# A change to a kernel

A Trainium2 kernel in raw Bass. Each change is traced through the code before it is run; then its result is given, and at the end why.

## The reference

~~~python
import numpy as np
import jax
import jax.numpy as jnp
def _softmax(x, axis=-1):
    return jax.nn.softmax(x, axis=axis)
def _gelu(x):
    return jax.nn.gelu(x, approximate=True)
def _silu(x):
    return jax.nn.silu(x)
def _sigmoid(x):
    return jax.nn.sigmoid(x)
def _layernorm(x, axis=-1, eps=1e-5):
    m = jnp.mean(x, axis=axis, keepdims=True)
    v = jnp.var(x, axis=axis, keepdims=True)
    return (x - m) / jnp.sqrt(v + eps)
def _scatter_add(tgt, idx, src, axis=0):
    return tgt.at[idx].add(src)
def _segment_sum(src, seg, n):
    return jax.ops.segment_sum(src, seg, n)
kernel_name = 'mk_adj_resnorm_d2_adj_128_f85322'
def setup_inputs(seed: int = 0):
    np.random.seed(seed)
    _w = jnp.asarray
    def _rec_inputs():
        import jax
        import jax.numpy as jnp
        _gk = jax.random.key(seed)
        x = -0.000929 + 1 * jax.random.normal(jax.random.fold_in(_gk, 1), (8192, 128), jnp.float32)
        _a = jax.random.bernoulli(jax.random.fold_in(_gk, 2), 0.00195312, (8192, 8192))
        _a = jnp.logical_or(_a, jnp.swapaxes(_a, -1, -2))
        _a = jnp.logical_or(_a, jnp.eye(8192, dtype=bool))
        _af = _a.astype(jnp.float32)
        adj = _af
        return x, adj
    x, adj = _rec_inputs()
    def _L0_gnn_setup():
        import jax, jax.numpy as jnp
        import numpy as np
        N, EMB, HID = (8192, 128, 128)
        key = jax.random.key(seed)
        k1, k2, k3, k4, k5, k6, k7, k8 = jax.random.split(key, 8)
        inlayer = jax.random.normal(k1, (N, EMB), dtype=jnp.float32)
        inlayer2 = jax.random.normal(k2, (N, 2 * EMB), dtype=jnp.float32)
        adj_mat = jax.random.randint(k3, (N, N), 0, 2).astype(jnp.float32)
        W1 = jax.random.normal(k4, (HID, 2 * EMB), dtype=jnp.float32) / np.sqrt(2 * EMB)
        w2 = jax.random.normal(k5, (HID,), dtype=jnp.float32) / np.sqrt(HID)
        b2 = jax.random.normal(k6, (), dtype=jnp.float32) * 0.01
        w3 = jax.random.normal(k7, (HID,), dtype=jnp.float32) / np.sqrt(HID)
        b3 = jax.random.normal(k8, (), dtype=jnp.float32) * 0.01
        return {'inlayer': inlayer, 'inlayer2': inlayer2, 'adj_mat': adj_mat, 'W1': W1, 'w2': w2, 'b2': b2, 'w3': w3, 'b3': b3}
    _L0_gnn_all = _L0_gnn_setup()
    _L0_gnn_in = {k: v for k, v in _L0_gnn_all.items() if k in ('inlayer2', 'W1', 'w2', 'b2', 'w3', 'b3', )}
    del _L0_gnn_all
    def _L1_gnn_setup():
        import jax, jax.numpy as jnp
        import numpy as np
        N = 8192
        D = 128
        EDGE_P = 0.005
        key = jax.random.key(seed)
        kx, ka, kb = jax.random.split(key, 3)
        x = jax.random.normal(kx, (N, D), dtype=jnp.float32)
        adj = (jax.random.uniform(ka, (N, N)) < EDGE_P).astype(jnp.float32)
        adj = jnp.maximum(adj, jnp.eye(N, dtype=jnp.float32))
        beta = jax.random.uniform(kb, (1,), dtype=jnp.float32)
        return {'x': x, 'adj': adj, 'beta': beta}
    _L1_gnn_all = _L1_gnn_setup()
    _L1_gnn_in = {k: v for k, v in _L1_gnn_all.items() if k in ('beta', )}
    del _L1_gnn_all
    return {
        "x": x,
        "adj": adj,
        "L0_gnn_inlayer2": _L0_gnn_in["inlayer2"],
        "L0_gnn_W1": _L0_gnn_in["W1"],
        "L0_gnn_w2": _L0_gnn_in["w2"],
        "L0_gnn_b2": _L0_gnn_in["b2"],
        "L0_gnn_w3": _L0_gnn_in["w3"],
        "L0_gnn_b3": _L0_gnn_in["b3"],
        "L1_gnn_beta": _L1_gnn_in["beta"],
    }
def reference(x, adj, L0_gnn_inlayer2, L0_gnn_W1, L0_gnn_w2, L0_gnn_b2, L0_gnn_w3, L0_gnn_b3, L1_gnn_beta):
    import jax
    import jax.numpy as jnp
    def _L0_gnn_ref(inlayer, inlayer2, adj_mat, W1, w2, b2, w3, b3):
        import jax, jax.numpy as jnp
        import numpy as np
        N, EMB, HID = (8192, 128, 128)
        in_fts = jnp.einsum('ne,he->nh', inlayer2, W1)
        f1 = in_fts @ w2 + b2
        f2 = in_fts @ w3 + b3
        logits = f1[:, None] + f2[None, :]
        logits = adj_mat * logits
        bias_mat = -1000000000.0 * (1.0 - (adj_mat > 0).astype(jnp.float32))
        coefs = jax.nn.softmax(jax.nn.leaky_relu(logits, 0.01) + bias_mat, axis=1)
        vals = coefs @ inlayer
        return vals
    def _L1_gnn_ref(x, adj, beta):
        import jax, jax.numpy as jnp
        import numpy as np
        N = 8192
        D = 128
        EDGE_P = 0.005
        norm2 = jnp.linalg.norm(x, axis=1, keepdims=True)
        cos = beta[0] * (x @ x.T) / (norm2 @ norm2.T + 1e-07)
        masked = cos + (1.0 - adj) * -1000000000.0
        P = jax.nn.softmax(masked, axis=1)
        return P @ x
    x = _layernorm(x + _L0_gnn_ref(x, L0_gnn_inlayer2, adj, L0_gnn_W1, L0_gnn_w2, L0_gnn_b2, L0_gnn_w3, L0_gnn_b3), axis=-1)
    x = _layernorm(x + _L1_gnn_ref(x, adj, L1_gnn_beta), axis=-1)
    return x
_drawn_inputs = setup_inputs
def setup_inputs(seed=0):
    import zlib
    import numpy as np
    out = dict(_drawn_inputs(seed))
    spreads = {}
    factors = {}
    for name, (base, spread) in spreads.items():
        noise = np.random.default_rng([zlib.crc32(name.encode()), seed]).standard_normal(out[name].shape)
        drawn = base * np.exp(spread * noise) if base else spread * noise
        out[name] = jnp.asarray(drawn.astype(out[name].dtype))
    for name, factor in factors.items():
        out[name] = (out[name] * factor).astype(out[name].dtype)
    return out
~~~

## The kernel

This version passes the check below. Parts that the changes do not touch are left out, as marked.

~~~python
from contextlib import ExitStack
import numpy as np
import concourse.bass as bass
from concourse import mybir
F32 = mybir.dt.float32
BF16 = mybir.dt.bfloat16
F16 = mybir.dt.float16
U16 = mybir.dt.uint16
U8 = mybir.dt.uint8
ALU = mybir.AluOpType
ACT = mybir.ActivationFunctionType
AX_X = mybir.AxisListType.X
ds = bass.ds
P = 128
N = 8192
D = 128
E2 = 256
JT = N // P
BLK = 512
NB = N // BLK
TB = BLK // P
GJ = 2
NG = JT // GJ
GW = GJ * BLK
CJ = 16
NC = JT // CJ
CG = CJ // GJ
BITS = 16
WPT = P // BITS
WB = BLK // BITS
SJ = 4
NS = JT // SJ
XA = D + 1
M0 = 4 * XA
M1 = 264
ONE = 7
HI = 8
LO = HI + D
M1N = M1 - ONE
PC = 8
SLOPE = 0.01
EPS = 1e-5
COS_EPS = 1e-7
BIG = 2.0 ** 100
TINY = 2.0 ** -100
XS = 32.0
MR = 4
AHEAD = 4
E0 = 12
E1 = 7
def wait(eng, sem, value):
    if isinstance(value, int) and value <= 0:
        return
    eng.wait_ge(sem, value)
def build_program(nc, x, adj, in2, w1, w2, b2, w3, b3, beta, ident_d, powers_d, out):
# ... lines 56 to 58 left out
    adj_rows = adj.rearrange("(b p t) c -> b p t c", p=P, t=TB)
    f1_dram = nc.dram_tensor("f1_scratch", (JT, P), F32, kind="Internal").ap()
    f1_blocks = f1_dram.rearrange("(b t) p -> b (t p)", t=TB)
    xs_dram = nc.dram_tensor("x1_scratch", (N, 4 * D), F16, kind="Internal").ap()
    xs_rows = xs_dram.rearrange("(t p) d -> p t d", p=P)
    with ExitStack() as whole:
        def keep(name, shape, dtype):
            return whole.enter_context(nc.sbuf_tensor(name, shape, dtype))
# ... lines 67 to 72 left out
        with ExitStack() as first:
            def sb(name, shape, dtype):
                return first.enter_context(nc.sbuf_tensor(name, shape, dtype))
            t = dict(
# ... lines 77 to 82 left out
                words=first.enter_context(nc.psum_tensor("words", [P, 2, 512], F32)),
                s_adj=[first.enter_context(nc.semaphore(name)) for name in ("s_adj_a", "s_adj_b")],
                s_read=first.enter_context(nc.semaphore("s_read")),
                s_bits=first.enter_context(nc.semaphore("s_bits")),
# ... lines 87 to 93 left out
def load_adj(nc, sp, t, adj_rows, b, c):
    s = c % 2
    wait(sp, t["s_read"], b * NS + (c - 1))
    sp.dma_start(t["stage"][:, s * TB * SJ * P:(s + 1) * TB * SJ * P].rearrange("p (t c) -> p t c", t=TB),
                 adj_rows[b, :, :, c * SJ * P:(c + 1) * SJ * P]).then_inc(t["s_adj"][s], 16)
# ... lines 99 to 111 left out
def take_words(nc, act, t, bits, b, c):
    act.wait_ge(t["s_read"], (b * NC + c + 1) * (NS // NC))
    nc.scalar.activation(
        bits[:, ds((b * NC + c) * CJ * WB, CJ * WB)].rearrange("p (j g t) -> p j g t", t=TB, g=WPT),
        t["words"][:, c % 2, :].rearrange("p (j t g) -> p j g t", t=TB, g=WPT), ACT.Copy).then_inc(t["s_bits"], 1)
def prepare(nc, adj_rows, bits, x_rows, in2_rows, w1, w2, b2, w3, b3, beta, ident_d, powers_d, f1_dram,
            ident16, ones16, mhalf, beta_scale, beta_shift, t):
    mov, f2big, alpha, gamma = t["mov"], t["f2big"], t["alpha"], t["gamma"]
    tiny_hi, tiny_lo = t["tiny_hi"], t["tiny_lo"]
    STEPS = JT // PC
    with ExitStack() as ctx:
        def sb(name, shape, dtype):
            return ctx.enter_context(nc.sbuf_tensor(name, shape, dtype))
        def sem(name):
            return ctx.enter_context(nc.semaphore(name))
# ... lines 127 to 153 left out
        ps_v = ctx.enter_context(nc.psum_tensor("ps_v", [P, 2 * E2], F32))
        ps_c = ctx.enter_context(nc.psum_tensor("ps_c", [P, 512], F32))
        ps_f = ctx.enter_context(nc.psum_tensor("ps_f", [P, 512], F32))
        ps_m = ctx.enter_context(nc.psum_tensor("ps_m", [P, 512], F32))
        ps_s = ctx.enter_context(nc.psum_tensor("ps_s", [P, 512], F32))
# ... lines 159 to 175 left out
        s_hi = sem("s_hi")
# ... lines 177 to 181 left out
        def _(sp):
            loads = [(ident[:, :], ident_d), (powers32[:, :], powers_d), (w1_sb[:, :], w1),
                     (w_col[:, 0:1], w2.rearrange("(h o) -> h o", o=1)),
                     (w_col[:, 1:2], w3.rearrange("(h o) -> h o", o=1)),
                     (row3[:, 0:1], b2), (row3[:, 1:2], b3),
                     (row3[:, 2:3], beta.rearrange("(a b) -> a b", a=1))]
            for dst, src in loads:
                sp.dma_start(dst, src).then_inc(s_const, 16)
            for c in range(NS):
                if 2 <= c < STEPS:
                    sp.wait_ge(s_f, c + 1)
                load_adj(nc, sp, t, adj_rows, 0, c)
            for c in range(2):
                load_adj(nc, sp, t, adj_rows, 1, c)
            sp.wait_ge(s_f1sb, 1)
            sp.dma_start(f1_dram, f1t[:, :]).then_inc(s_f1out, 16)
            sp.wait_ge(s_f1out, 16)
        @block.tensor
        def _(pe):
            pe.wait_ge(s_ones, 3)
            pe.wait_ge(s_rep, 2)
            pe.wait_ge(s_const, 16 * 8)
            for w in range(2):
                mm = nc.tensor.matmul(ps_v[:, w * E2:(w + 1) * E2], w_rep[:, w, :], w1_sb[:, :], start=True, stop=True)
            mm = nc.tensor.matmul(ps_c[:, 0:3], ones32[0:1, :], row3[:, :], start=True, stop=True)
            mm.then_inc(s_v, 1)
            nc.tensor.matmul(ps_f[:, 0:1], ones32[0:1, :], ones32[0:1, 0:1], start=True, stop=True).then_inc(s_cs, 2)
            for load in range(STEPS):
                pack_load(nc, pe, t, 0, load)
            pe.wait_ge(s_mx, 1)
            nc.tensor.transpose(ps_m[0:1, 0:P], mx[:, :], ident[:, :]).then_inc(s_mrow, 1)
            pe.wait_ge(s_mx, 2)
            nc.tensor.matmul(ps_m[:, P:P + 1], ones32[0:1, :], mx_one[:, :], start=True, stop=True,
                             skip_group_check=True).then_inc(s_mrow, 1)
            pe.wait_ge(s_chain, 3)
            nc.tensor.transpose(ps_f[0:JT, 0:P], f1[:, :], ident[:, :]).then_inc(s_f1t, 1)
            for k in range(STEPS):
                pack_load(nc, pe, t, 0, NS - STEPS + k)
                pe.wait_ge(s_xin[k % 2], (k // 2 + 1) * 16)
                pe.wait_ge(s_wx, k * 2 + 2)
                for j in range(PC):
                    mm = nc.tensor.matmul(ps_s[0:1, 0:XA], ones32[:, 0:1], x_ring[:, k % 2, j, :],
                                          start=False, stop=False, skip_group_check=True)
                mm.then_inc(s_cs, 1)
        @block.gpsimd
        def _(pool):
            nc.gpsimd.memset(mhalf[:, :], -0.5)
            for k in range(STEPS):
                pool.wait_ge(s_f, k + 1)
                pool.dma_start(in2_ring[:, k % 2, :, :], in2_rows[:, k * PC:(k + 1) * PC, :]).then_inc(s_in2[k % 2], 16)
            for k in range(STEPS):
                pool.wait_ge(s_cs, k + 1)
                pool.dma_start(x_ring[:, k % 2, :, 0:D], x_rows[:, k * PC:(k + 1) * PC, :]).then_inc(s_xin[k % 2], 16)
        @block.scalar
        def _(act):
            act.wait_ge(s_v, 1)
            nc.scalar.activation(v[:, :, :], ps_v[:, :].rearrange("p (w e) -> p w e", w=2), ACT.Copy)
            nc.scalar.activation(cols3[:, :], ps_c[:, 0:3], ACT.Copy).then_inc(s_vsb, 1)
            take_words(nc, act, t, bits, 0, 0)
            take_words(nc, act, t, bits, 0, 1)
            act.wait_ge(s_chain, 1)
            nc.scalar.activation(b_col[:, :], f2[:, :], ACT.Exp)
            nc.scalar.activation(d_col[:, :], f2[:, :], ACT.Exp, scale=SLOPE).then_inc(s_exp, 1)
            act.wait_ge(s_chain, 7)
            nc.scalar.activation(alpha[:, :], za[:, :], ACT.Exp)
            nc.scalar.activation(gamma[:, :], zg[:, :], ACT.Exp).then_inc(s_exp, 1)
            act.wait_ge(s_vsb, 1)
            nc.scalar.activation(beta_scale[:, :], cols3[:, 2:3], ACT.Copy, scale=1.0 / (XS * XS))
            for k in range(STEPS):
                if k == STEPS // 2:
                    take_words(nc, act, t, bits, 0, 2)
                for w in range(2):
                    act.wait_ge(s_wx, k * 2 + w + 1)
                    nc.scalar.activation(mov[:, ds(k * PC, PC), 2 * w * XA:(2 * w + 1) * XA],
                                         wx[:, k % 2, w, :, :], ACT.Copy).then_inc(s_hi, 1)
# ... lines 257 to 259 left out
            def chain(instruction):
                links[0] += 1
                instruction.then_inc(s_chain, 1)
                dve.wait_ge(s_chain, links[0])
# ... lines 264 to 311 left out
            def products(k):
                dve.wait_ge(s_xin[k % 2], (k // 2 + 1) * 16)
                wait(dve, s_lo, 2 * (k - 1))
                for w, factor in enumerate((b_col, d_col)):
                    nc.vector.tensor_tensor(
                        wx[:, k % 2, w, :, :], x_ring[:, k % 2, :, :],
                        factor[:, k * PC:(k + 1) * PC].unsqueeze(2).to_broadcast([P, PC, XA]), ALU.mult).then_inc(s_wx, 1)
            def low_parts(k):
                for w in range(2):
                    dve.wait_ge(s_hi, k * 2 + w + 1)
                    nc.vector.tensor_tensor(
                        mov[:, k * PC:(k + 1) * PC, (2 * w + 1) * XA:(2 * w + 2) * XA], wx[:, k % 2, w, :, :],
                        mov[:, k * PC:(k + 1) * PC, 2 * w * XA:(2 * w + 1) * XA], ALU.subtract).then_inc(s_lo, 1)
# ... lines 325 to 335 left out
def norm_rows(nc, dve, s_step, done, rows, stats, mv, ve):
    def statistics():
        dve.wait_ge(s_step, done)
        for i in range(TB):
            ins = nc.vector.bn_stats(stats[:, i, :], rows[:, i, :])
        ins.then_inc(s_step, 1)
    def moments():
        dve.wait_ge(s_step, done + 1)
        nc.vector.memset(ve[:, :], 0.0)
        for i in range(TB):
            ins = nc.vector.bn_aggr(mv[:, i, :], stats[:, i, :])
        ins.then_inc(s_step, 1)
    def variance():
        dve.wait_ge(s_step, done + 2)
        nc.vector.tensor_scalar(ve[:, :], mv[:, :, 1], EPS, None, ALU.add).then_inc(s_step, 1)
    return statistics, moments, variance
def chunk_words(bits, b, c):
    return bits[:, ds((b * NC + c) * CJ * WB, CJ * WB)].rearrange("p (j w) -> p j w", w=WB)
def layer0(nc, adj_rows, x_rows, f1_blocks, xs_rows, bits, ones16, mhalf, t):
    mov, f2big, alpha, gamma = t["mov"], t["f2big"], t["alpha"], t["gamma"]
    tiny_hi, tiny_lo = t["tiny_hi"], t["tiny_lo"]
    s_bits = t["s_bits"]
    with ExitStack() as ctx:
        def sb(name, shape, dtype):
            return ctx.enter_context(nc.sbuf_tensor(name, shape, dtype))
        def sem(name):
            return ctx.enter_context(nc.semaphore(name))
# ... lines 363 to 369 left out
        part = sb("part0", [P, TB, XA], F32)
        sums = sb("sums0", [P, TB, XA], F32)
        y = sb("y0", [P, TB, D], F32)
        x1 = sb("x1", [P, TB, D], F32)
        x1_out = sb("x1_out", [P, TB, 4 * D], F16)
        inv = sb("inv0", [P, TB], F32)
        stats = sb("stats0", [P, TB, 6], F32)
        mv = sb("mv0", [P, TB, 2], F32)
        ve = sb("ve0", [P, TB], F32)
        rstd = sb("rstd0", [P, TB], F32)
        n2 = sb("n2", [P, TB], F32)
        rnorm = sb("rnorm", [P, TB], F32)
        acc = ctx.enter_context(nc.psum_tensor("acc0", [P, TB, 512], F32))
        mask16 = mask[:, :].bitcast(BF16)
        s_f1row = sem("s_f1row")
        s_f1use = sem("s_f1use")
        s_side = sem("s_side")
        s_mask = sem("s_mask")
# ... lines 388 to 393 left out
        s_step = sem("s_step0")
        s_x = sem("s_x")
        s_pow = sem("s_pow0")
        s_rn = sem("s_rn")
        s_hi = sem("s_hi0")
        s_st = sem("s_st")
        block = ctx.enter_context(nc.Block())
        @block.sync
        def _(sp):
            def load_f1(b):
                wait(sp, s_f1use, b)
                sp.dma_start(f1_next[:, :], f1_blocks[ds(b, 1), :].broadcast_to([P, BLK])).then_inc(s_f1row, 16)
            def load_x(b):
                wait(sp, s_step, (b - 1) * E0 + 2)
                sp.dma_start(x_blk[:, :, :], x_rows[:, ds(b * TB, TB), :]).then_inc(s_x, 16)
            def store_x1(b):
                sp.wait_ge(s_step, (b + 1) * E0)
                sp.dma_start(xs_rows[:, ds(b * TB, TB), :], x1_out[:, :, :]).then_inc(s_st, 16)
            load_f1(0)
            for c in range(2, NS // 2):
                load_adj(nc, sp, t, adj_rows, 1, c)
            load_f1(1)
            load_x(0)
            for c in range(NS // 2, NS):
                load_adj(nc, sp, t, adj_rows, 1, c)
            with sp.Fori(1, NB - 1) as b:
                for c in range(NS):
                    load_adj(nc, sp, t, adj_rows, b + 1, c)
                    if c == NS // 2:
                        load_f1(b + 1)
                    if c == NS - 3:
                        store_x1(b - 1)
                        load_x(b)
            store_x1(NB - 2)
            load_x(NB - 1)
            store_x1(NB - 1)
            sp.wait_ge(s_st, 16 * (NB + 1))
        @block.tensor
        def _(pe):
            def block_sums(b, packs):
                for g in range(NG):
                    pe.wait_ge(s_lower, b * NG + g + 1)
                    for i in range(TB):
                        if g == 0:
                            pe.wait_ge(s_open, b * TB + i + 1)
                            for n, row in enumerate((tiny_hi, tiny_lo)):
                                nc.tensor.matmul(acc[:, i, 0:2 * XA], ones16[0:1, :], row[:, :],
                                                 start=(n == 0), stop=False, skip_group_check=True)
                        for j in range(GJ):
                            for w, weights in enumerate((upper, lower)):
                                for half in range(2):
                                    at = (2 * w + half) * XA
                                    mm = nc.tensor.matmul(
                                        acc[:, i, w * XA:(w + 1) * XA],
                                        weights[:, g % MR, j, i * P:(i + 1) * P],
                                        mov[:, g * GJ + j, at:at + XA],
                                        start=False, stop=False, skip_group_check=True)
                        if g == NG - 1 and i < TB - 1:
                            mm.then_inc(s_tile, 1)
                    mm.then_inc(s_used, 1)
                    if packs and g % 2 == 1:
                        pack_load(nc, pe, t, b + 1, g // 2)
            with pe.Fori(0, NB - 1) as b:
                block_sums(b, True)
            block_sums(NB - 1, False)
        @block.scalar
        def _(act):
            def finish_part(b):
                act.wait_ge(s_open, (b + 1) * TB)
                for i in range(TB):
                    if i < TB - 1:
                        act.wait_ge(s_tile, b * (TB - 1) + i + 1)
                    else:
                        act.wait_ge(s_used, (b + 1) * NG)
                    nc.scalar.activation(part[:, i, :], acc[:, i, XA:2 * XA], ACT.Copy,
                                         scale=gamma[:, ds(b * TB + i, 1)]).then_inc(s_part, 1)
            def finish_x1_high(b):
                act.wait_ge(s_step, b * E0 + 6)
                act.wait_ge(s_st, b * 16 + 16)
                nc.scalar.activation(x1_out[:, :, 0:D], x1[:, :, :], ACT.Copy).then_inc(s_hi, 1)
            def finish_xn_high(b):
                act.wait_ge(s_step, b * E0 + 10)
                nc.scalar.activation(x1_out[:, :, 2 * D:3 * D], y[:, :, :], ACT.Copy).then_inc(s_hi, 1)
            def block_sides(b, finish, packs):
                act.wait_ge(s_f1row, (b + 1) * 16)
                wait(act, s_side, b * NG)
                nc.scalar.activation(f1_row[:, :], f1_next[:, :], ACT.Copy).then_inc(s_f1use, 1)
                act.wait_ge(s_f1use, b + 1)
                for g in range(NG):
                    wait(act, s_upper, b * NG + g - 1)
                    for j in range(GJ):
                        jt = g * GJ + j
                        ins = nc.scalar.activation(side[:, g % 2, j * BLK:(j + 1) * BLK], f1_row[:, :], ACT.Relu,
                                                   bias=f2big[:, jt:jt + 1], scale=BIG)
                    ins.then_inc(s_side, 1)
                    if g == CG - 1:
                        take_words(nc, act, t, bits, b, NC - 1)
                    elif packs and g % CG == CG - 1:
                        take_words(nc, act, t, bits, b + 1, g // CG - 1)
                    if finish:
                        if g == 1:
                            finish_part(b - 1)
                        if g == 11:
                            finish_x1_high(b - 1)
                        if g == 15:
                            finish_xn_high(b - 1)
            block_sides(0, False, True)
            with act.Fori(1, NB - 1) as b:
                block_sides(b, True, True)
            block_sides(NB - 1, True, False)
            finish_part(NB - 1)
            finish_x1_high(NB - 1)
            finish_xn_high(NB - 1)
        @block.gpsimd
        def _(pool):
            with pool.Fori(0, NB) as b:
                pool.wait_ge(s_step, b * E0 + 5)
                nc.gpsimd.tensor_tensor(rstd[:, :], ve[:, :], mhalf[:, :], ALU.pow).then_inc(s_pow, 1)
                pool.wait_ge(s_step, b * E0 + 9)
                nc.gpsimd.tensor_tensor(rnorm[:, :], n2[:, :], mhalf[:, :], ALU.pow).then_inc(s_rn, 1)
        @block.vector
        def _(dve):
            def spread(b, c):
                wait(dve, s_lower, b * NG + c * CG)
                dve.wait_ge(s_bits, b * NC + c + 1)
                source = chunk_words(bits, b, c)
                target = mask[:, :].rearrange("p (j k w) -> p j k w", k=BITS, w=WB)
                for k in range(BITS):
                    shift, op = (14 - k, ALU.logical_shift_left) if k < 15 else (1, ALU.logical_shift_right)
                    ins = nc.vector.tensor_scalar(target[:, :, k, :], source, shift, 0x4000, op, ALU.bitwise_and)
                ins.then_inc(s_mask, 1)
            def make_upper(b, g):
                m = (g % CG) * GW
                dve.wait_ge(s_side, b * NG + g + 1)
                if g % CG == 0:
                    dve.wait_ge(s_mask, b * NC + g // CG + 1)
                wait(dve, s_used, b * NG + g + 1 - MR)
                nc.vector.tensor_tensor(upper[:, g % MR, :, :].rearrange("p j i -> p (j i)"), side[:, g % 2, :],
                                        mask16[:, m:m + GW], ALU.min).then_inc(s_upper, 1)
            def make_lower(b, g):
                m = (g % CG) * GW
                dve.wait_ge(s_upper, b * NG + g + 1)
                nc.vector.tensor_tensor(lower[:, g % MR, :, :].rearrange("p j i -> p (j i)"), mask16[:, m:m + GW],
                                        upper[:, g % MR, :, :].rearrange("p j i -> p (j i)"),
                                        ALU.subtract).then_inc(s_lower, 1)
            def finish(b):
                base = b * E0
                def gather_sums():
                    for i in range(TB):
                        dve.wait_ge(s_part, b * TB + i + 1)
                        nc.vector.scalar_tensor_tensor(
                            out=sums[:, i, :], in0=acc[:, i, 0:XA], scalar=alpha[:, ds(b * TB + i, 1)],
                            in1=part[:, i, :], op0=ALU.mult, op1=ALU.add).then_inc(s_open, 1)
                def invert():
                    dve.wait_ge(s_open, (b + 2) * TB)
                    nc.vector.reciprocal(inv[:, :], sums[:, :, D]).then_inc(s_step, 1)
                def residual():
                    dve.wait_ge(s_step, base + 1)
                    dve.wait_ge(s_x, (b + 1) * 16)
                    for i in range(TB):
                        ins = nc.vector.scalar_tensor_tensor(
                            out=y[:, i, :], in0=sums[:, i, 0:D], scalar=inv[:, i:i + 1], in1=x_blk[:, i, :],
                            op0=ALU.mult, op1=ALU.add)
                    ins.then_inc(s_step, 1)
                statistics, moments, variance = norm_rows(nc, dve, s_step, base + 2, y, stats, mv, ve)
                def scale_rows():
                    dve.wait_ge(s_pow, b + 1)
                    for i in range(TB):
                        ins = nc.vector.tensor_scalar(x1[:, i, :], y[:, i, :], mv[:, i, 0:1], rstd[:, i:i + 1],
                                                      ALU.subtract, ALU.mult)
                    ins.then_inc(s_step, 1)
                def norm_a():
                    nc.vector.tensor_tensor(n2[:, :], rstd[:, :], rstd[:, :], ALU.mult).then_inc(s_step, 1)
                def norm_b():
                    dve.wait_ge(s_step, base + 7)
                    nc.vector.tensor_tensor(n2[:, :], n2[:, :], mv[:, :, 1], ALU.mult).then_inc(s_step, 1)
                def norm_c():
                    dve.wait_ge(s_step, base + 8)
                    nc.vector.tensor_scalar(n2[:, :], n2[:, :], float(D), COS_EPS, ALU.mult, ALU.add)\
                        .then_inc(s_step, 1)
                def normed_rows():
                    dve.wait_ge(s_rn, b + 1)
                    for i in range(TB):
                        ins = nc.vector.tensor_scalar(y[:, i, :], x1[:, i, :], rnorm[:, i:i + 1], XS,
                                                      ALU.mult, ALU.mult)
                    ins.then_inc(s_step, 1)
                def x1_low():
                    dve.wait_ge(s_hi, b * 2 + 1)
                    nc.vector.tensor_tensor(x1_out[:, :, D:2 * D], x1[:, :, :], x1_out[:, :, 0:D],
                                            ALU.subtract).then_inc(s_step, 1)
                def xn_low():
                    dve.wait_ge(s_hi, b * 2 + 2)
                    nc.vector.tensor_tensor(x1_out[:, :, 3 * D:4 * D], y[:, :, :], x1_out[:, :, 2 * D:3 * D],
                                            ALU.subtract).then_inc(s_step, 1)
                return {1: gather_sums, 2: invert, 3: residual, 4: statistics, 5: moments, 6: variance,
                        8: scale_rows, 9: norm_a, 10: norm_b, 11: norm_c, 13: normed_rows, 14: x1_low, 18: xn_low}
            def block_masks(b, steps):
                for g in range(NG):
                    if g % CG == 0:
                        spread(b, g // CG)
                    make_upper(b, g)
                    if g % CG:
                        make_lower(b, g - 1)
                    if g % CG == CG - 1:
                        make_lower(b, g)
                    if g in steps:
                        steps[g]()
            nc.vector.memset(inv[:, :], 0.0).then_inc(s_open, TB)
            nc.vector.memset(n2[:, :], 0.0).then_inc(s_st, 16)
            block_masks(0, {})
            with dve.Fori(1, NB) as b:
# ... lines 605 to 607 left out
def layer1(nc, xs_rows, out_rows, bits, ident16, ones16, mhalf, beta_scale, beta_shift):
    TT = 4
    TL = 2 * TT
    LS = 4
    with ExitStack() as ctx:
        def sb(name, shape, dtype):
            return ctx.enter_context(nc.sbuf_tensor(name, shape, dtype))
        def sem(name):
            return ctx.enter_context(nc.semaphore(name))
        mov = sb("mov1", [P, JT, M1], F16)
        xnt = sb("xnt", [P, 2, N], F16)
        mask = sb("mask1", [P, CJ * BLK // 2], U16)
        exps = sb("exps", [P, 2, GW], F32)
        wts = sb("wts", [P, MR * GW], F32)
# ... lines 622 to 626 left out
        sums = sb("sums1", [P, TB, XA], F32)
        inv = sb("inv1", [P, TB], F32)
        y = sb("y1", [P, TB, D], F32)
        result = sb("result", [P, TB, D], F32)
        stats = sb("stats1", [P, TB, 6], F32)
        mv = sb("mv1", [P, TB, 2], F32)
        ve = sb("ve1", [P, TB], F32)
        rstd = sb("rstd1", [P, TB], F32)
        acc = ctx.enter_context(nc.psum_tensor("acc1", [P, TB, 512], F32))
        scores = ctx.enter_context(nc.psum_tensor("scores", [P, 2, GJ, BLK], F32))
        mask8 = mask[:, :].bitcast(U8)
        wts_hi = wts[:, :].bitcast(BF16)
        xn_in = wts[:, :].bitcast(F16).rearrange("p (t d) -> p t d", d=2 * D)
        s_mov = sem("s_mov")
        s_one = sem("s_one")
        s_xn = [sem(f"s_xn_{k}") for k in range(LS)]
# ... lines 643 to 655 left out
        s_open = sem("s_open1")
        s_step = sem("s_step1")
        s_pow = sem("s_pow1")
        s_st = sem("s_st1")
        block = ctx.enter_context(nc.Block())
        @block.sync
        def _(sp):
            for k in range(JT // TL):
                wait(sp, s_turn, 2 * (k - LS + 1))
                at = k % LS * TL
                sp.dma_start(xn_in[:, at:at + TL, :], xs_rows[:, k * TL:(k + 1) * TL, 2 * D:4 * D])\
                    .then_inc(s_xn[k % LS], 16)
            for k in range(JT // PC):
                sp.dma_start(mov[:, k * PC:(k + 1) * PC, HI:M1],
                             xs_rows[:, k * PC:(k + 1) * PC, 0:2 * D]).then_inc(s_mov, 16)
            def store(b):
                sp.wait_ge(s_step, (b + 1) * E1)
                sp.dma_start(out_rows[:, ds(b * TB, TB), :], result[:, :, :]).then_inc(s_st, 16)
            with sp.Fori(0, NB) as b:
                store(b)
            sp.wait_ge(s_st, 16 * (NB + 1))
        @block.tensor
        def _(pe):
            for k in range(JT // TT):
                load = k // 2
                if k % 2 == 0:
                    pe.wait_ge(s_xn[load % LS], (load // LS + 1) * 16)
                wait(pe, s_thi, k - 1)
                wait(pe, s_tlo, k - 1)
                for half in range(2):
                    for i in range(TT):
# ... lines 687 to 692 left out
            def make_scores(b, g, slot, n):
                wait(pe, s_exps, n - 1)
                for j in range(GJ):
                    for m, (left, right) in enumerate(((0, 0), (0, 1), (1, 0))):
                        mm = nc.tensor.matmul(scores[:, slot, j, :],
                                              xnt[:, left, ds((g * GJ + j) * P, P)],
                                              xnt[:, right, ds(b * BLK, BLK)],
                                              start=(m == 0), stop=(m == 2))
                mm.then_inc(s_scores, 1)
# ... lines 702 to 719 left out
                def chunk(c, start, end):
                    for q in range(CG):
                        g = c * CG + q
                        weigh(b, g, q, start and q == 0, end and q == CG - 1)
                        if not end or q < CG - AHEAD:
                            make_scores(b, g + AHEAD, (q + AHEAD) % 2, b * NG + g + AHEAD)
                        elif not last:
                            make_scores(b + 1, q - (CG - AHEAD), (q + AHEAD) % 2, b * NG + g + AHEAD)
# ... lines 728 to 744 left out
        def _(act):
            for k in range(JT // TT):
                act.wait_ge(s_turn, k + 1)
                nc.scalar.activation(xnt[:, 0, k * TT * P:(k + 1) * TT * P], scores[:, k % 2, 0, :],
                                     ACT.Copy).then_inc(s_thi, 1)
            def make_exps(b, g):
                act.wait_ge(s_scores, b * NG + g + 1)
                wait(act, s_wts, b * NG + g - 1)
                nc.scalar.activation(exps[:, g % 2, :], scores[:, g % 2, :, :].rearrange("p j i -> p (j i)"), ACT.Exp,
                                     bias=beta_shift[:, 0:1], scale=beta_scale[:, 0:1]).then_inc(s_exps, 1)
            def finish_part(b):
                act.wait_ge(s_open, (b + 1) * TB)
                for i in range(TB):
                    if i < TB - 1:
                        act.wait_ge(s_tile, b * (TB - 1) + i + 1)
                    else:
                        act.wait_ge(s_used, (b + 1) * NG)
                    nc.scalar.activation(part[:, i, 1:XA], acc[:, i, XA:M1N], ACT.Copy).then_inc(s_part, 1)
            def block_exps(b, finish):
                for g in range(NG):
                    make_exps(b, g)
                    if finish and g == 1:
                        finish_part(b - 1)
            block_exps(0, False)
            with act.Fori(1, NB) as b:
                block_exps(b, True)
            finish_part(NB - 1)
        @block.gpsimd
        def _(pool):
            with pool.Fori(0, NB) as b:
                pool.wait_ge(s_step, b * E1 + 6)
                nc.gpsimd.tensor_tensor(rstd[:, :], ve[:, :], mhalf[:, :], ALU.pow).then_inc(s_pow, 1)
        @block.vector
        def _(dve):
            nc.vector.memset(mov[:, :, ONE:HI], 1.0).then_inc(s_one, 1)
            nc.vector.memset(part[:, :, 0:1], 0.0).then_inc(s_open, TB)
            nc.vector.memset(inv[:, :], 0.0).then_inc(s_st, 16)
            for k in range(JT // TT):
                dve.wait_ge(s_turn, k + 1)
                nc.vector.tensor_copy(xnt[:, 1, k * TT * P:(k + 1) * TT * P], scores[:, k % 2, 1, :]).then_inc(s_tlo, 1)
            dve.wait_ge(s_cs, 1)
            nc.vector.tensor_scalar(tiny32[:, :], acc[0:1, 0, 0:M1N], TINY, None, ALU.mult).then_inc(s_cs, 1)
            dve.wait_ge(s_cs, 2)
            nc.vector.tensor_copy(tiny_hi[:, :], tiny32[:, :]).then_inc(s_cs, 1)
            dve.wait_ge(s_cs, 3)
            nc.vector.tensor_tensor(tiny_lo[:, :], tiny32[:, :], tiny_hi[:, :], ALU.subtract).then_inc(s_tiny, 1)
            def spread(b, c):
                wait(dve, s_wts, b * NG + c * CG)
                source = chunk_words(bits, b, c)
                target = mask[:, :].rearrange("p (j k w) -> p j k w", k=BITS // 2, w=WB)
                for k in range(BITS // 2):
                    ins = nc.vector.tensor_scalar(target[:, :, k, :], source, k, 0x0101,
                                                  ALU.logical_shift_right, ALU.bitwise_and)
                ins.then_inc(s_mask, 1)
            def make_weights(b, g):
                m = (g % CG) * GW
                at = (g % MR) * GW
                dve.wait_ge(s_exps, b * NG + g + 1)
                if g % CG == 0:
                    dve.wait_ge(s_mask, b * NC + g // CG + 1)
                wait(dve, s_used, b * NG + g + 1 - MR)
                rows = "p (j h r) -> p j h r"
                nc.vector.tensor_tensor(wts[:, at:at + GW].rearrange(rows, j=GJ, h=2),
                                        exps[:, g % 2, :].rearrange(rows, j=GJ, h=2),
                                        mask8[:, m:m + GW].rearrange("p (j r h) -> p j h r", j=GJ, h=2),
                                        ALU.mult).then_inc(s_wts, 1)
            def make_low(b, g):
                at = (g % MR) * GW
                dve.wait_ge(s_wts, b * NG + g + 1)
                nc.vector.tensor_tensor(low[:, g % MR, :, :].rearrange("p j i -> p (j i)"), wts[:, at:at + GW],
                                        wts_hi[:, 2 * at + 1:2 * (at + GW):2], ALU.subtract).then_inc(s_low, 1)
            def finish(b):
                base = b * E1
                def gather_sums():
                    for i in range(TB):
                        dve.wait_ge(s_part, b * TB + i + 1)
                        nc.vector.tensor_tensor(sums[:, i, :], acc[:, i, 0:XA], part[:, i, :], ALU.add)\
                            .then_inc(s_open, 1)
                def invert():
                    dve.wait_ge(s_open, (b + 2) * TB)
                    nc.vector.reciprocal(inv[:, :], sums[:, :, 0]).then_inc(s_step, 1)
                def residual_high():
                    dve.wait_ge(s_step, base + 1)
                    for i in range(TB):
                        ins = nc.vector.scalar_tensor_tensor(
                            out=y[:, i, :], in0=sums[:, i, 1:XA], scalar=inv[:, i:i + 1],
                            in1=mov[:, b * TB + i, HI:LO], op0=ALU.mult, op1=ALU.add)
                    ins.then_inc(s_step, 1)
                def residual_low():
                    dve.wait_ge(s_step, base + 2)
                    nc.vector.tensor_tensor(y[:, :, :], y[:, :, :], mov[:, ds(b * TB, TB), LO:M1],
                                            ALU.add).then_inc(s_step, 1)
                statistics, moments, variance = norm_rows(nc, dve, s_step, base + 3, y, stats, mv, ve)
                def scale_rows():
                    dve.wait_ge(s_pow, b + 1)
                    dve.wait_ge(s_st, b * 16 + 16)
                    for i in range(TB):
                        ins = nc.vector.tensor_scalar(result[:, i, :], y[:, i, :], mv[:, i, 0:1], rstd[:, i:i + 1],
                                                      ALU.subtract, ALU.mult)
                    ins.then_inc(s_step, 1)
                return {1: gather_sums, 2: invert, 3: residual_high, 4: residual_low, 5: statistics, 6: moments,
                        7: variance, 9: scale_rows}
            def block_weights(b, steps):
                for g in range(NG):
                    if g % CG == 0:
                        spread(b, g // CG)
                    make_weights(b, g)
                    if g % CG:
                        make_low(b, g - 1)
                    if g % CG == CG - 1:
                        make_low(b, g)
                    if g in steps:
                        steps[g]()
# ... lines 858 to 862 left out
def kernel(**inputs):
# ... lines 864 to 875 left out
    def dram(name):
        a = arrays[name]
        return nc.dram_tensor(name, a.shape, mybir.dt.from_np(a.dtype), kind="ExternalInput").ap()
    aps = [dram("in_" + name) for name in names]
    out = nc.dram_tensor("out", (N, D), F32, kind="ExternalOutput").ap()
# ... lines 881 to 884 left out
~~~

## The check

Each version is built for the chip and then run in the instruction-level simulator with its race detector on. The run must end, and the outputs must be finite and agree with the reference within bounds. A version can fail by a data race, a semaphore race, a deadlock, NaN or inf, wrong values, a read of memory that it has not written, or a refusal by the build. The simulator fills memory that was never written with NaN and refuses most reads of bytes that still belong to an earlier tile.

## Change 1, to the kernel above

~~~diff
--- before.py
+++ after.py
@@ -47,7 +47,8 @@
 MR = 4
 AHEAD = 4
 E0 = 12
-E1 = 7
+E1 = 6
+XS0 = 6 * D
 def wait(eng, sem, value):
     if isinstance(value, int) and value <= 0:
         return
@@ -59,7 +60,7 @@
     adj_rows = adj.rearrange("(b p t) c -> b p t c", p=P, t=TB)
     f1_dram = nc.dram_tensor("f1_scratch", (JT, P), F32, kind="Internal").ap()
     f1_blocks = f1_dram.rearrange("(b t) p -> b (t p)", t=TB)
-    xs_dram = nc.dram_tensor("x1_scratch", (N, 4 * D), F16, kind="Internal").ap()
+    xs_dram = nc.dram_tensor("x1_scratch", (N, XS0), F16, kind="Internal").ap()
     xs_rows = xs_dram.rearrange("(t p) d -> p t d", p=P)
     with ExitStack() as whole:
         def keep(name, shape, dtype):
@@ -370,8 +371,7 @@
         part = sb("part0", [P, TB, XA], F32)
         sums = sb("sums0", [P, TB, XA], F32)
         y = sb("y0", [P, TB, D], F32)
-        x1 = sb("x1", [P, TB, D], F32)
-        x1_out = sb("x1_out", [P, TB, 4 * D], F16)
+        x1_flat = sb("x1_flat", [P, TB * XS0], F16)
         inv = sb("inv0", [P, TB], F32)
         stats = sb("stats0", [P, TB, 6], F32)
         mv = sb("mv0", [P, TB, 2], F32)
@@ -381,6 +381,8 @@
         rnorm = sb("rnorm", [P, TB], F32)
         acc = ctx.enter_context(nc.psum_tensor("acc0", [P, TB, 512], F32))
         mask16 = mask[:, :].bitcast(BF16)
+        x1_out = x1_flat[:, :].rearrange("p (t d) -> p t d", t=TB)
+        x1 = x1_flat[:, :].bitcast(F32).rearrange("p (t d) -> p t d", t=TB)[:, :, 0:D]
         s_f1row = sem("s_f1row")
         s_f1use = sem("s_f1use")
         s_side = sem("s_side")
@@ -408,7 +410,7 @@
                 sp.dma_start(x_blk[:, :, :], x_rows[:, ds(b * TB, TB), :]).then_inc(s_x, 16)
             def store_x1(b):
                 sp.wait_ge(s_step, (b + 1) * E0)
-                sp.dma_start(xs_rows[:, ds(b * TB, TB), :], x1_out[:, :, :]).then_inc(s_st, 16)
+                sp.dma_start(xs_rows[:, ds(b * TB, TB), :], x1_out).then_inc(s_st, 16)
             load_f1(0)
             for c in range(2, NS // 2):
                 load_adj(nc, sp, t, adj_rows, 1, c)
@@ -421,9 +423,9 @@
                     load_adj(nc, sp, t, adj_rows, b + 1, c)
                     if c == NS // 2:
                         load_f1(b + 1)
-                    if c == NS - 3:
+                        load_x(b)
+                    if c == NS - 1:
                         store_x1(b - 1)
-                        load_x(b)
             store_x1(NB - 2)
             load_x(NB - 1)
             store_x1(NB - 1)
@@ -469,11 +471,10 @@
                                          scale=gamma[:, ds(b * TB + i, 1)]).then_inc(s_part, 1)
             def finish_x1_high(b):
                 act.wait_ge(s_step, b * E0 + 6)
-                act.wait_ge(s_st, b * 16 + 16)
-                nc.scalar.activation(x1_out[:, :, 0:D], x1[:, :, :], ACT.Copy).then_inc(s_hi, 1)
+                nc.scalar.activation(x1_out[:, :, 2 * D:3 * D], x1, ACT.Copy).then_inc(s_hi, 1)
             def finish_xn_high(b):
                 act.wait_ge(s_step, b * E0 + 10)
-                nc.scalar.activation(x1_out[:, :, 2 * D:3 * D], y[:, :, :], ACT.Copy).then_inc(s_hi, 1)
+                nc.scalar.activation(x1_out[:, :, 4 * D:5 * D], y[:, :, :], ACT.Copy).then_inc(s_hi, 1)
             def block_sides(b, finish, packs):
                 act.wait_ge(s_f1row, (b + 1) * 16)
                 wait(act, s_side, b * NG)
@@ -493,9 +494,9 @@
                     if finish:
                         if g == 1:
                             finish_part(b - 1)
-                        if g == 11:
+                        if g == 18:
                             finish_x1_high(b - 1)
-                        if g == 15:
+                        if g == 26:
                             finish_xn_high(b - 1)
             block_sides(0, False, True)
             with act.Fori(1, NB - 1) as b:
@@ -558,6 +559,7 @@
                 statistics, moments, variance = norm_rows(nc, dve, s_step, base + 2, y, stats, mv, ve)
                 def scale_rows():
                     dve.wait_ge(s_pow, b + 1)
+                    dve.wait_ge(s_st, b * 16 + 16)
                     for i in range(TB):
                         ins = nc.vector.tensor_scalar(x1[:, i, :], y[:, i, :], mv[:, i, 0:1], rstd[:, i:i + 1],
                                                       ALU.subtract, ALU.mult)
@@ -579,14 +581,14 @@
                     ins.then_inc(s_step, 1)
                 def x1_low():
                     dve.wait_ge(s_hi, b * 2 + 1)
-                    nc.vector.tensor_tensor(x1_out[:, :, D:2 * D], x1[:, :, :], x1_out[:, :, 0:D],
+                    nc.vector.tensor_tensor(x1_out[:, :, 3 * D:4 * D], x1, x1_out[:, :, 2 * D:3 * D],
                                             ALU.subtract).then_inc(s_step, 1)
                 def xn_low():
                     dve.wait_ge(s_hi, b * 2 + 2)
-                    nc.vector.tensor_tensor(x1_out[:, :, 3 * D:4 * D], y[:, :, :], x1_out[:, :, 2 * D:3 * D],
+                    nc.vector.tensor_tensor(x1_out[:, :, 5 * D:6 * D], y[:, :, :], x1_out[:, :, 4 * D:5 * D],
                                             ALU.subtract).then_inc(s_step, 1)
-                return {1: gather_sums, 2: invert, 3: residual, 4: statistics, 5: moments, 6: variance,
-                        8: scale_rows, 9: norm_a, 10: norm_b, 11: norm_c, 13: normed_rows, 14: x1_low, 18: xn_low}
+                return {1: gather_sums, 2: invert, 5: residual, 10: statistics, 11: moments, 12: variance,
+                        14: scale_rows, 18: norm_a, 19: norm_b, 20: norm_c, 22: normed_rows, 23: x1_low, 27: xn_low}
             def block_masks(b, steps):
                 for g in range(NG):
                     if g % CG == 0:
@@ -627,11 +629,13 @@
         sums = sb("sums1", [P, TB, XA], F32)
         inv = sb("inv1", [P, TB], F32)
         y = sb("y1", [P, TB, D], F32)
+        x1_blk = sb("x1_blk", [P, TB * D], F32)
         result = sb("result", [P, TB, D], F32)
         stats = sb("stats1", [P, TB, 6], F32)
         mv = sb("mv1", [P, TB, 2], F32)
         ve = sb("ve1", [P, TB], F32)
         rstd = sb("rstd1", [P, TB], F32)
+        shift = sb("shift", [P, TB], F32)
         acc = ctx.enter_context(nc.psum_tensor("acc1", [P, TB, 512], F32))
         scores = ctx.enter_context(nc.psum_tensor("scores", [P, 2, GJ, BLK], F32))
         mask8 = mask[:, :].bitcast(U8)
@@ -656,6 +660,8 @@
         s_open = sem("s_open1")
         s_step = sem("s_step1")
         s_pow = sem("s_pow1")
+        s_x = sem("s_x1")
+        s_norm = sem("s_norm")
         s_st = sem("s_st1")
         block = ctx.enter_context(nc.Block())
         @block.sync
@@ -663,16 +669,23 @@
             for k in range(JT // TL):
                 wait(sp, s_turn, 2 * (k - LS + 1))
                 at = k % LS * TL
-                sp.dma_start(xn_in[:, at:at + TL, :], xs_rows[:, k * TL:(k + 1) * TL, 2 * D:4 * D])\
+                sp.dma_start(xn_in[:, at:at + TL, :], xs_rows[:, k * TL:(k + 1) * TL, 4 * D:6 * D])\
                     .then_inc(s_xn[k % LS], 16)
             for k in range(JT // PC):
                 sp.dma_start(mov[:, k * PC:(k + 1) * PC, HI:M1],
-                             xs_rows[:, k * PC:(k + 1) * PC, 0:2 * D]).then_inc(s_mov, 16)
+                             xs_rows[:, k * PC:(k + 1) * PC, 2 * D:4 * D]).then_inc(s_mov, 16)
+            def load_x1(b):
+                wait(sp, s_step, (b - 1) * E1 + 2)
+                sp.dma_start(x1_blk[:, :].bitcast(F16).rearrange("p (t d) -> p t d", t=TB),
+                             xs_rows[:, ds(b * TB, TB), 0:2 * D]).then_inc(s_x, 16)
             def store(b):
-                sp.wait_ge(s_step, (b + 1) * E1)
+                sp.wait_ge(s_norm, (b + 2) * TB)
                 sp.dma_start(out_rows[:, ds(b * TB, TB), :], result[:, :, :]).then_inc(s_st, 16)
-            with sp.Fori(0, NB) as b:
-                store(b)
+            load_x1(0)
+            with sp.Fori(1, NB) as b:
+                load_x1(b)
+                store(b - 1)
+            store(NB - 1)
             sp.wait_ge(s_st, 16 * (NB + 1))
         @block.tensor
         def _(pe):
@@ -760,25 +773,35 @@
                     else:
                         act.wait_ge(s_used, (b + 1) * NG)
                     nc.scalar.activation(part[:, i, 1:XA], acc[:, i, XA:M1N], ACT.Copy).then_inc(s_part, 1)
+            def finish_norm(b):
+                act.wait_ge(s_step, (b + 1) * E1)
+                act.wait_ge(s_st, b * 16 + 16)
+                for i in range(TB):
+                    nc.scalar.activation(result[:, i, :], y[:, i, :], ACT.Identity, bias=shift[:, i:i + 1],
+                                         scale=rstd[:, i:i + 1]).then_inc(s_norm, 1)
             def block_exps(b, finish):
                 for g in range(NG):
                     make_exps(b, g)
                     if finish and g == 1:
                         finish_part(b - 1)
+                    if finish and g == 18:
+                        finish_norm(b - 1)
             block_exps(0, False)
             with act.Fori(1, NB) as b:
                 block_exps(b, True)
             finish_part(NB - 1)
+            finish_norm(NB - 1)
         @block.gpsimd
         def _(pool):
             with pool.Fori(0, NB) as b:
-                pool.wait_ge(s_step, b * E1 + 6)
+                pool.wait_ge(s_step, b * E1 + 5)
                 nc.gpsimd.tensor_tensor(rstd[:, :], ve[:, :], mhalf[:, :], ALU.pow).then_inc(s_pow, 1)
         @block.vector
         def _(dve):
             nc.vector.memset(mov[:, :, ONE:HI], 1.0).then_inc(s_one, 1)
             nc.vector.memset(part[:, :, 0:1], 0.0).then_inc(s_open, TB)
             nc.vector.memset(inv[:, :], 0.0).then_inc(s_st, 16)
+            nc.vector.memset(ve[:, :], 0.0).then_inc(s_norm, TB)
             for k in range(JT // TT):
                 dve.wait_ge(s_turn, k + 1)
                 nc.vector.tensor_copy(xnt[:, 1, k * TT * P:(k + 1) * TT * P], scores[:, k % 2, 1, :]).then_inc(s_tlo, 1)
@@ -823,27 +846,23 @@
                 def invert():
                     dve.wait_ge(s_open, (b + 2) * TB)
                     nc.vector.reciprocal(inv[:, :], sums[:, :, 0]).then_inc(s_step, 1)
-                def residual_high():
+                def residual():
                     dve.wait_ge(s_step, base + 1)
+                    dve.wait_ge(s_norm, b * TB + TB)
+                    dve.wait_ge(s_x, (b + 1) * 16)
                     for i in range(TB):
                         ins = nc.vector.scalar_tensor_tensor(
                             out=y[:, i, :], in0=sums[:, i, 1:XA], scalar=inv[:, i:i + 1],
-                            in1=mov[:, b * TB + i, HI:LO], op0=ALU.mult, op1=ALU.add)
+                            in1=x1_blk[:, i * D:(i + 1) * D], op0=ALU.mult, op1=ALU.add)
                     ins.then_inc(s_step, 1)
-                def residual_low():
-                    dve.wait_ge(s_step, base + 2)
-                    nc.vector.tensor_tensor(y[:, :, :], y[:, :, :], mov[:, ds(b * TB, TB), LO:M1],
-                                            ALU.add).then_inc(s_step, 1)
-                statistics, moments, variance = norm_rows(nc, dve, s_step, base + 3, y, stats, mv, ve)
-                def scale_rows():
+                statistics, moments, variance = norm_rows(nc, dve, s_step, base + 2, y, stats, mv, ve)
+                def less_mean():
                     dve.wait_ge(s_pow, b + 1)
-                    dve.wait_ge(s_st, b * 16 + 16)
-                    for i in range(TB):
-                        ins = nc.vector.tensor_scalar(result[:, i, :], y[:, i, :], mv[:, i, 0:1], rstd[:, i:i + 1],
-                                                      ALU.subtract, ALU.mult)
-                    ins.then_inc(s_step, 1)
-                return {1: gather_sums, 2: invert, 3: residual_high, 4: residual_low, 5: statistics, 6: moments,
-                        7: variance, 9: scale_rows}
+                    nc.vector.scalar_tensor_tensor(
+                        out=shift[:, :], in0=mv[:, :, 0], scalar=-1.0, in1=rstd[:, :],
+                        op0=ALU.mult, op1=ALU.mult).then_inc(s_step, 1)
+                return {1: gather_sums, 2: invert, 4: residual, 6: statistics, 10: moments, 11: variance,
+                        13: less_mean}
             def block_weights(b, steps):
                 for g in range(NG):
                     if g % CG == 0:
~~~

### Trace

1. Hunks in order.
 - Constants: `E1` goes 7→6; `XS0 = 6 * D` = 768.
 - `xs_dram` rows go from 512 to 768 F16.
 - Layer 0: `x1` and `x1_out` become views of one `x1_flat` [P, 3072] F16.
 - Sync, layer 0: `load_x(b)` moves to c = 8, `store_x1(b-1)` to c = 15.
 - Scalar, layer 0: the `s_st` wait goes; outputs move to 2D:3D and 4D:5D; calls move to g = 18 and 26.
 - Vector, layer 0: `scale_rows` gains the `s_st` wait; low parts move; steps are respaced.
 - Layer 1: new `x1_blk`, `shift`, `s_x`, `s_norm`; new `load_x1`, `finish_norm`, `less_mean`; the two residual steps become one; `store` waits on `s_norm`.

2. Do the views of `x1_flat` overlap? A t-row is 768 F16 = 1536 bytes. The F32 view has 1536 elements, 384 per t; `[:, :, 0:D]` is bytes 0 to 511, F16 columns 0 to 255. High x1 is 256:384, low 384:512, high xn 512:640, low xn 640:768. These are disjoint and cover the row, so the store reads no unwritten byte. F32 starts are multiples of 512 bytes, hence aligned. Space in layer 0 is unchanged: 2048 + 4096 = 6144.

3. Do the column moves agree? Layer 1 takes `4 * D:6 * D` into `xn_in` (256 wide), `2 * D:4 * D` into `HI:M1` (264 − 8 = 256), and `0:2 * D` into `x1_blk`. The last destination is [P, 512] F32 as 1024 F16, with t = 4 and d = 256. Shapes and bytes match.

4. Step counts, layer 0: invert 1, residual 2, statistics 3, moments 4, variance 5, scale 6, norm_a to norm_c 7 to 9, normed 10, x1_low 11, xn_low 12. `E0` = 12 stands, and the waits at +5, +6, +9, +10 point at the right producers.

5. Is `x1_flat` reused before its store ends? `scale_rows(b)` has `dve.wait_ge(s_st, b * 16 + 16)`. For b = 0, 16 comes from the `n2` memset. For b = 1, 32 needs store 0. For b = 15, 256 needs store 14. Only one store can be outstanding, because the next waits for `s_step` past this wait, so the full 16 is meaningful. Scalar's copy lost its own wait, but `s_step >= b*E0 + 6` follows `scale_rows`, which follows the store. The xn copy waits for +10, later still. Ordered through Vector.

6. Can Sync's new order deadlock? Take b = 1. `load_x(1)` at c = 8 waits `s_step >= 2`, residual(0), which Vector runs in block 1 at g = 5. That needs `s_x >= 16` from `load_x(0)`, issued before the loop, and `s_part` from Scalar at g = 1. Neither needs loads 9 to 15 of block 2. `store_x1(0)` at c = 15 waits 12, xn_low at g = 27, after load 15 has been issued. Pack 15 on TensorE comes at g = 31 and its load is already out. Block 2's load 0 is next needed by pack 0 in block 2. A middle trip b = 7: `scale_rows(6)` at g = 14 needs store 5, issued at the end of Sync's trip 6, whose conditions lie in block 6. Last: store 14, `load_x(15)` (waits 14·12 + 2), store 15; the final wait of 16·17 = 272 is the seed plus 16 stores. No cycle.

7. Do Scalar and Vector block each other in layer 0? Scalar at g = 18 waits for scale (Vector g = 14). Vector may need sides up to 14 by then, already made. x1_low at g = 23 needs the copy at 18; side 23 needs upper 22. Scalar at 26 waits for normed rows (Vector g = 22); xn_low at 27 follows. Each wait points backward. `y` is not rewritten by residual(b+1) until xn_low(b) has seen `s_hi`.

8. Layer 1 counts: invert 1, residual 2, statistics 3 (`base + 2` passed), moments 4, variance 5, less_mean 6. Pool waits `b * E1 + 5`; `E1` = 6 agrees.

9. `x1_blk`: `load_x1(0)` has value −4 and skips the wait. `load_x1(1)` waits 2, residual(0). Residual(b) waits `(b + 1) * 16`; load b+1 cannot start before it, so at most one load is in flight on `s_x`. The xs rows were stored under layer 0, whose Sync stream ended on `s_st >= 272`.

10. `s_norm`: the `ve` memset adds 4, then Scalar adds 4 per block. Residual(0) waits 4; residual(1) waits 8, all of finish_norm(0); residual(15) waits 64. Store(0) waits 8, store(15) waits 68 = 4 + 64. Can Scalar's increments stand in for the memset's? finish_norm(0) waits `s_step >= 6`, after residual(0) has passed the 4. No ambiguity.

11. WAR on what finish_norm reads: `y` is rewritten by residual(b+1) after the `s_norm` wait; `rstd` by Pool after variance(b+1), hence after it; `shift` in less_mean(b+1), later still. Is `result` free? `s_st >= b*16 + 16` says store(b−1) landed. `ve` is rewritten only after less_mean has waited on `s_pow`.

12. Layer 1 liveness. Trip b = 1: Sync loads x1 block 1 after residual(0) (Vector block 1, g = 4), then store(0) waits finish_norm(0) (Scalar block 1, g = 18), which waits less_mean(0) (Vector g = 13) and Pool. Residual(1) comes in block 2. Last: residual(15) waits `s_norm` 64 from Scalar block 15, then finish_norm(15), store 15. Tail calls on Vector are in omitted lines; the dictionary keeps the order. No cycle.

13. Operand legality. `ACT.Identity` takes [P,1] bias and scale, which the Trainium skill's ScalarE page states as `func(scale * in + bias)`; Identity there is filler in every set. Result is y·rstd − mean·rstd, equal to the old form. `scalar_tensor_tensor` has an immediate and two SBUF inputs on all partitions, so equal quadrants. `residual` reads SBUF only. Producers: `mv` came before variance's wait, `rstd` is covered by `s_pow`, `shift` by `s_step` 6 before Scalar. Layer 1 grows by about 2 KiB; printed large buffers, with `bits` at 64 KiB, leave ample room.

14. Can F32 bits travelling as F16 count as NaN? The low half of an F32 has five ones in F16's exponent field about once in 32 values, so the `x1_flat` store and the `x1_blk` load carry patterns that read as F16 NaN. No arithmetic takes those columns as F16: Scalar and Vector use the F32 view, and layer 1's F16 loads start at 2D. A copy moves bytes. Whether the simulator tests a DMA's elements by declared type is not shown; this stays a risk, without a line that makes it a fault.

15. Weighing: no race, semaphore ambiguity, cycle or unwritten read was found. The riskiest new access is `scale_rows` writing F32 into the buffer being stored, closed by `dve.wait_ge(s_st, b * 16 + 16)`. What remains is the F16 view of F32 bits in two DMAs, which would show as NaN. The forecast is a pass.

Verdict before the run: it passes the check (chance of passing: 77 in 100).

### Result

The version produced NaN or inf.

~~~text
NonfiniteError: x1_flat has 2041 nan elements, 0.5190531412760417%
~~~

## Trying a fix

Step 14 names this fault. `x1_flat` holds 128 · 3072 = 393216 F16 elements, and 2041 of them is 0.519 %; 65536 low halves of `x1` over 32 predict 2048. The store, and likewise the `x1_blk` load, must move the bits as `U16`.

~~~diff
--- before.py
+++ after.py
@@ -61,5 +61,5 @@
     f1_dram = nc.dram_tensor("f1_scratch", (JT, P), F32, kind="Internal").ap()
     f1_blocks = f1_dram.rearrange("(b t) p -> b (t p)", t=TB)
-    xs_dram = nc.dram_tensor("x1_scratch", (N, XS0), F16, kind="Internal").ap()
+    xs_dram = nc.dram_tensor("x1_scratch", (N, XS0), U16, kind="Internal").ap()
     xs_rows = xs_dram.rearrange("(t p) d -> p t d", p=P)
     with ExitStack() as whole:
@@ -372,5 +372,5 @@
         sums = sb("sums0", [P, TB, XA], F32)
         y = sb("y0", [P, TB, D], F32)
-        x1_flat = sb("x1_flat", [P, TB * XS0], F16)
+        x1_flat = sb("x1_flat", [P, TB * XS0], U16)
         inv = sb("inv0", [P, TB], F32)
         stats = sb("stats0", [P, TB, 6], F32)
@@ -382,5 +382,5 @@
         acc = ctx.enter_context(nc.psum_tensor("acc0", [P, TB, 512], F32))
         mask16 = mask[:, :].bitcast(BF16)
-        x1_out = x1_flat[:, :].rearrange("p (t d) -> p t d", t=TB)
+        x1_out = x1_flat[:, :].bitcast(F16).rearrange("p (t d) -> p t d", t=TB)
         x1 = x1_flat[:, :].bitcast(F32).rearrange("p (t d) -> p t d", t=TB)[:, :, 0:D]
         s_f1row = sem("s_f1row")
@@ -411,5 +411,6 @@
             def store_x1(b):
                 sp.wait_ge(s_step, (b + 1) * E0)
-                sp.dma_start(xs_rows[:, ds(b * TB, TB), :], x1_out).then_inc(s_st, 16)
+                sp.dma_start(xs_rows[:, ds(b * TB, TB), :],
+                             x1_flat[:, :].rearrange("p (t d) -> p t d", t=TB)).then_inc(s_st, 16)
             load_f1(0)
             for c in range(2, NS // 2):
@@ -642,4 +643,5 @@
         wts_hi = wts[:, :].bitcast(BF16)
         xn_in = wts[:, :].bitcast(F16).rearrange("p (t d) -> p t d", d=2 * D)
+        xs_half = xs_rows.bitcast(F16)
         s_mov = sem("s_mov")
         s_one = sem("s_one")
@@ -670,12 +672,12 @@
                 wait(sp, s_turn, 2 * (k - LS + 1))
                 at = k % LS * TL
-                sp.dma_start(xn_in[:, at:at + TL, :], xs_rows[:, k * TL:(k + 1) * TL, 4 * D:6 * D])\
+                sp.dma_start(xn_in[:, at:at + TL, :], xs_half[:, k * TL:(k + 1) * TL, 4 * D:6 * D])\
                     .then_inc(s_xn[k % LS], 16)
             for k in range(JT // PC):
                 sp.dma_start(mov[:, k * PC:(k + 1) * PC, HI:M1],
-                             xs_rows[:, k * PC:(k + 1) * PC, 2 * D:4 * D]).then_inc(s_mov, 16)
+                             xs_half[:, k * PC:(k + 1) * PC, 2 * D:4 * D]).then_inc(s_mov, 16)
             def load_x1(b):
                 wait(sp, s_step, (b - 1) * E1 + 2)
-                sp.dma_start(x1_blk[:, :].bitcast(F16).rearrange("p (t d) -> p t d", t=TB),
+                sp.dma_start(x1_blk[:, :].bitcast(U16).rearrange("p (t d) -> p t d", t=TB),
                              xs_rows[:, ds(b * TB, TB), 0:2 * D]).then_inc(s_x, 16)
             def store(b):
~~~

The two transfers that carry F32 bits now have `U16` on both sides, a type without NaN, while the loads that feed arithmetic keep F16 views of finite values. Sizes, columns and semaphore counts do not move. New risks are `bitcast` on the three-dimensional DRAM view `xs_rows`, at equal element size, and a later fault in layer 1 that the first stop hid. Both look small. Chance of passing: 82 in 100.

The patched version passed the check.

The run confirms that `U16` declarations and views quiet the check; nothing was run on a chip. The patch silences: the same bytes reach the same places, and no order, overlap or part of the change is given up. Of the 2048 low-half patterns in 65536 with five exponent ones, two are infinities, so 2046 NaN are predicted. "must move the bits as `U16`" is too strong: the try shows one sufficient type. No run tested the `x1_blk` hunk alone.

## Why change 1 failed

The rule comes from the message: the simulator judges bits read through an F16 view by the F16 type even where they hold F32. The reader is likely `store_x1(0)`; no instruction is named. By the Trainium skill's DMA page a plain copy is a memcpy and a cast needs differing dtypes or a float32r destination. Both sides were F16, so only the check objects; not run on a chip. Before the change, `x1` was a separate F32 tensor and `x1_out` held only F16 values.

The trace in hindsight. Step 14 reached the cause and then set it aside. It closed with "A copy moves bytes" and called the rest "a risk, without a line that makes it a fault". It left open whether the simulator tests a DMA's elements by declared type, and the forecast assumed that it does not.

The check's text already fails a version for NaN or inf and says that unwritten memory is filled with NaN, so values are inspected. The printed declaration `x1_flat = sb("x1_flat", [P, TB * XS0], F16)` and the store from `x1_out` give the type under which a read would be inspected. Counting the low halves would have made NaN a near certainty once such a test exists. The patched version leaves that data as it is and gives the storage an integer type.

Step 6 also slips: the Sync trip after b = 1 loads block 3, so pack 0 of that trip takes block 3's load 0, not block 2's. Its finding of no cycle is unaffected. Step 7's "side 23 needs upper 22" is one too high as an index: `wait(act, s_upper, b * NG + g - 1)` asks for 22 uppers of the block, the last being upper 21, and the order it argues still holds.

To carry over. When F32 data shares a buffer declared F16 and is moved under the F16 type, count the low halves that read as F16 NaN, because this simulator reported such elements by the F16 type. Declaring the shared bytes as an integer type of the same width, with F16 and F32 views for the arithmetic, passed here.
